# A change to a kernel

A Trainium2 kernel in raw Bass. Each change is traced through the code before it is run; then its result is given, and at the end why.

## The inputs

From the reference program:

~~~python
kernel_name = 'mk_decoder_preln_d1_seqx_r4_a886c4'
~~~

The reference program's inputs, by name, type and shape:

~~~text
x: float32 [4, 1024, 256]
ctx_1024: float32 [4, 77, 256]
L0_attn_WQ: float32 [256, 256]
L0_attn_WK: float32 [256, 256]
L0_attn_WO: float32 [256, 256]
L0_attn_Winv: float32 [256, 256]
L0_attn_U_b: float32 [256, 64]
L0_attn_V_b: float32 [256, 64]
L0_attn_W_b: float32 [256, 64]
L0_attn_bias_b: float32 [256]
L0_attn_U_t: float32 [256, 64]
L0_attn_V_t: float32 [256, 64]
L0_attn_W_t: float32 [256, 64]
L0_attn_X_t: float32 [256, 64]
L0_attn_bias_t: float32 [256]
L0_attn_alpha_bi: float32 []
L0_attn_alpha_tri: float32 []
L0_xattn_q_w: float32 [256, 256]
L0_xattn_k_w: float32 [256, 256]
L0_xattn_norm_w: float32 [256]
L0_xattn_gate_w: float32 [256, 256]
L0_xattn_gate_b: float32 [256]
L0_ffn_w_gate: float32 [704, 256]
L0_ffn_w_up: float32 [704, 256]
L0_ffn_w_down: float32 [256, 704]
~~~

## The kernel

This version passes the check below. Parts that the changes do not touch are left out, as marked.

~~~python
from contextlib import ExitStack
import concourse.bass as bass
from concourse import mybir
F32 = mybir.dt.float32
F32R = mybir.dt.float32r
BF16 = mybir.dt.bfloat16
I32 = mybir.dt.int32
ALU = mybir.AluOpType
ACT = mybir.ActivationFunctionType
AX = mybir.AxisListType
P = 128
LN_EPS = 1e-5
RMS_EPS = 1e-6
QBLOCK = 16
FP4_TOP = 6.0
SCALE_FLOOR = 1e-12
TIE_DOWN = 1.0 + 2.0 ** -22
EXPONENT_BITS = 0x7F800000
ROUNDER = 1.5 * 2.0 ** 22
MASKED = -1.0e30
START = 1
def decoder_layer(nc, x, ctx_in, WQ, WK, WO, Winv, U_b, V_b, W_b, bias_b, U_t, V_t, W_t, X_t, bias_t,
                  alpha_bi, alpha_tri, q_w, k_w, norm_w, gate_w, gate_b, w_gate, w_up, w_down, out):
    B, S, D = x.shape
    C = ctx_in.shape[1]
    R = U_b.shape[1]
    I = w_gate.shape[0]
    KD = D // P
    TPB = S // P
    NT = B * TPB
    HALF = TPB // 2
    HTOK = HALF * P
    KI = -(-I // P)
    ILAST = I - (KI - 1) * P
    CH = I // 2
    XB = D // QBLOCK
    HB = I // QBLOCK
    CTX0 = P - C
    SCALE = float(D) ** -0.5
    assert D == 2 * P and HTOK == 512 and R == 64 and CH <= 512 and C <= P and CH % QBLOCK == 0
    chunks = [[list(range(c, min(c + 4, i + 2))) for c in range(0, i + 2, 4)] for i in range(TPB)]
    chunk0 = [sum(len(c) for c in chunks[:i]) for i in range(TPB + 1)]
    CPB = chunk0[TPB]
    with ExitStack() as ctx:
        def sb(name, shape, dt=F32):
            return ctx.enter_context(nc.sbuf_tensor(name, shape, dt))
        def sem(name):
            return ctx.enter_context(nc.semaphore(name))
# ... lines 49 to 53 left out
        inv_count = sb("inv_count", [P, TPB])
# ... lines 55 to 70 left out
        gate_row = sb("gate_row", [P, D])
        ctx_rows = sb("ctx_rows", [C, B, D])
        inner = sb("inner", [P, KD, 2 * R])
        gwT = sb("gwT", [P, KD, D])
        proj_w = sb("proj_w", [P, KD, 6 * R])
        out_w1 = sb("out_w1", [P, D])
        out_w2 = sb("out_w2", [R + 1, D])
        att_w = sb("att_w", [P, KD, D])
        ctxT = sb("ctxT", [P, KD, B * C])
        ctx_keys = sb("ctx_keys", [P, KD, B * C])
        X = sb("X", [P, NT, D])
# ... lines 82 to 90 left out
        bi = sb("bi", [P, S])
        tri = sb("tri", [R + 1, S])
        st2 = sb("st2", [P, HALF, 6])
        mv2 = sb("mv2", [P, TPB, 2])
        sm = sb("sm", [P, 8, TPB])
        nrm = sb("nrm", [P, HALF, D])
        nT = sb("nT", [P, KD, S])
        tT = sb("tT", [P, KD, S])
        V = sb("V", [P, TPB, D])
        hid = sb("hid", [P, TPB, D])
        gz = sb("gz", [P, 2, D])
# ... lines 102 to 115 left out
        RAW = 2 * KI * D + KD * I
        RPB = RAW // B
        RBLK = RPB // QBLOCK
# ... lines 119 to 147 left out
        ps = ctx.enter_context(nc.psum_tensor("ps", [P, 8, 512], F32))
        flat = ps[:, :, :].rearrange("p b n -> p (b n)")
        w_in = [sem(f"w_in{k}") for k in range(6)]
# ... lines 151 to 158 left out
        s_proj, s_used, s_z, s_tri0, s_tri = (sem(n) for n in ("proj", "proj_used", "zE_ready", "tri0_ready", "tri_ready"))
        s_y, s_x1, s_st2, s_mv2, s_fac, s_fc = (sem(n) for n in ("y_ready", "x1_ready", "st2_s", "mv2_s", "factors", "factor_steps"))
        s_n, s_hid, s_v, s_base, s_t2, s_nT, s_tt, s_tT = (sem(n) for n in ("n_ready", "hid_ready", "V_ready", "base_ready", "t2", "nT_ready", "tt", "tT_ready"))
        s_g, s_gz, s_th = (sem(n) for n in ("gate_ready", "gz_ready", "th_ready"))
        s_S, s_mx, s_nb, s_exp, s_pt, s_pT, s_pv = (sem(n) for n in ("logits", "max_s", "nbias_s", "exp_done", "pt", "pT_ready", "pv"))
# ... lines 164 to 179 left out
        def rows(w):
            return w.rearrange("(j p) n -> p j n", p=P)
# ... lines 182 to 184 left out
            def load(k, *pairs):
                for dst, src in pairs:
                    sp.dma_start(dst, src, allow_slow_non_contiguous=len(src.shape) == 2 and src.shape[1] <= KD).then_inc(w_in[k], 16)
# ... lines 188 to 211 left out
        def _(pool):
# ... lines 213 to 215 left out
            def after(ins):
                ins.then_inc(s_pc, 1)
                steps[0] += 1
                pool.wait_ge(s_pc, steps[0])
# ... lines 220 to 233 left out
            def rstd_half(q, h):
                c = slice(h * HALF, (h + 1) * HALF)
                pool.wait_ge(s_mv1, q + 1)
                g.tensor_tensor(rstd1[:, c], mv[:, c, 1], powers[:, 0, 0:HALF], ALU.add).then_inc(s_ve1, 1)
                pool.wait_ge(s_ve1, q + 1)
                g.tensor_tensor(rstd1[:, c], rstd1[:, c], powers[:, 2, 0:HALF], ALU.pow).then_inc(s_rs1, 1)
            def z_half(q, h):
                pool.wait_ge(s_used, 5 * q + 4)
                if h or not isinstance(q, int) or q:
                    pool.wait_ge(s_tri, q)
                g.tensor_tensor(zE[:], scanE[:], inv_row[:, h * HTOK:(h + 1) * HTOK],
                                ALU.mult).then_inc(s_z, 1)
            def factors_half(b, h):
                q = b * 2 + h
                c = slice(h * HALF, (h + 1) * HALF)
                pool.wait_ge(s_mv2, q + 1)
                var = mv2[:, c, 1]
                seq = [
                    (sm[:, 0, c], var, powers[:, 0, 0:HALF], ALU.add),
                    (sm[:, 1, c], sm[:, 0, c], powers[:, 2, 0:HALF], ALU.pow),
                    (sm[:, 2, c], sm[:, 1, c], sm[:, 1, c], ALU.mult),
                    (sm[:, 3, c], sm[:, 2, c], var, ALU.mult),
                    (sm[:, 4, c], sm[:, 3, c], powers[:, 1, 0:HALF], ALU.add),
                    (sm[:, 5, c], sm[:, 4, c], powers[:, 2, 0:HALF], ALU.pow),
                    (sm[:, 6, c], sm[:, 4, c], powers[:, 3, 0:HALF], ALU.pow),
                    (sm[:, 7, c], sm[:, 1, c], sm[:, 5, c], ALU.mult),
                ]
                for k, (o, a, w, op) in enumerate(seq):
                    g.tensor_tensor(o, a, w, op).then_inc(s_fc, 1)
                    pool.wait_ge(s_fc, q * len(seq) + (k + 1))
                g.sem_inc(s_fac, 1)
            def values_half(b, h):
                q = b * 2 + h
                pool.wait_ge(s_n, q + 1)
                pool.wait_ge(s_pv, START + b * TPB)
                for i in range(h * HALF, (h + 1) * HALF):
                    last = g.tensor_tensor(V[:, i, :], nrm[:, i % HALF, :], norm_row[:], ALU.mult)
                last.then_inc(s_v, 1)
                pool.wait_ge(s_hid, q + 1)
                for i in range(h * HALF, (h + 1) * HALF):
                    last = g.tensor_tensor(X[:, b * TPB + i, :], X[:, b * TPB + i, :], hid[:, i, :], ALU.add)
                last.then_inc(s_base, 1)
            def wait_apart(col, sem_, value):
                pool.wait_ge(sem_, value)
                g.tensor_tensor(pool_carrier[:, col:col + 1], powers[:, 0, 0:1], powers[:, 1, 0:1], ALU.add)
            def raw_quarter(b):
                part = raw[:, bass.ds(b * RPB, RPB)] if not isinstance(b, int) else raw[:, b * RPB:(b + 1) * RPB]
                blk = part.rearrange("p (b k) -> p b k", k=QBLOCK)
                wide = lambda k: wsc[:, k, :].unsqueeze(2).broadcast_to([P, RBLK, QBLOCK])
                wait_apart(0, s_wsc, b + 1)
                g.tensor_tensor(blk, blk, wide(3), ALU.mult).then_inc(s_wy, 1)
                wait_apart(1, s_wm, b + 1)
                g.tensor_tensor(part, part, wm[:], ALU.add).then_inc(s_ws, 1)
                wait_apart(2, s_ws, b * 2 + 1)
                g.tensor_tensor(part, part, wm[:], ALU.subtract).then_inc(s_ws, 1)
                wait_apart(3, s_ws, b * 2 + 2)
                g.tensor_tensor(blk, blk, wide(1), ALU.mult).then_inc(s_wq, 1)
            def batch(b, more):
                for h in range(2):
                    factors_half(b, h)
                    if h == 0:
                        pool.wait_ge(w_in[3], 16 * 6)
                    values_half(b, h)
                if more:
                    for h in range(2):
                        rstd_half(b * 2 + (2 + h), h)
                        z_half(b * 2 + (2 + h), h)
                raw_quarter(b)
            pool.wait_ge(prep_v, 1)
            for h in range(2):
                rstd_half(h, h)
                z_half(h, h)
            with pool.Fori(0, B - 1) as b:
                batch(b, True)
            batch(B - 1, False)
            pool.wait_ge(s_mv3, NT)
            g.tensor_tensor(rstd3[:, 0, :], mv3[:, :, 1], powers[:, 0, :], ALU.add).then_inc(s_r3, 1)
            pool.wait_ge(s_r3, 1)
            g.tensor_tensor(rstd3[:, 0, :], rstd3[:, 0, :], powers[:, 2, :], ALU.pow).then_inc(s_r3, 1)
            def round_x(m):
                pool.wait_ge(s_xm, m + 1)
                g.tensor_tensor(xy, xy, xm, ALU.add).then_inc(s_xa, 1)
                pool.wait_ge(s_xa, m + 1)
                g.tensor_tensor(xy, xy, xm, ALU.subtract).then_inc(s_xr, 1)
                pool.wait_ge(s_xr, m + 1)
                if not (isinstance(m, int) and m == 0):
                    pool.wait_ge(s_t3, m)
                g.tensor_tensor(xq.rearrange("p (b k) -> p b k", k=QBLOCK), xy.rearrange("p (b k) -> p b k", k=QBLOCK),
                                xs[:, 1, :].unsqueeze(2).broadcast_to([P, XB, QBLOCK]), ALU.mult).then_inc(s_xq, 1)
            def round_h(n):
                pool.wait_ge(s_hm, n + 1)
                if not (isinstance(n, int) and n == 0):
                    pool.wait_ge(s_hq, n)
                g.tensor_tensor(ht, hy, hm, ALU.add).then_inc(s_ht, 1)
                pool.wait_ge(s_ht, n + 1)
                g.tensor_tensor(ht, ht, hm, ALU.subtract).then_inc(s_hr, 1)
            round_x(0)
# ... lines 331 to 339 left out
        def _(act):
            a = nc.scalar
            for s_ in (s_exp, s_pT, s_hqT):
                a.sem_inc(s_, START)
            def xnT_half(q, h):
                for j in range(2):
                    act.wait_ge(s_t1, q * 2 + (j + 1))
                    act.wait_ge(s_proj, q * 5)
                    a.activation(xnT[:, :, j * 2 * P:(j + 1) * 2 * P],
                                 ps[:, 6 + j, :].rearrange("p (k n) -> p k n", k=KD), ACT.Copy).then_inc(s_xnT, 1)
            def nT_pair(b, j):
                act.wait_ge(s_t2, START + b * 4 + (j + 1))
                a.activation(nT[:, :, j * 2 * P:(j + 1) * 2 * P],
                             ps[:, 4 + j % 2, :].rearrange("p (k n) -> p k n", k=KD), ACT.Copy).then_inc(s_nT, 1)
            def tT_half(b, h):
                for m in range(KD):
                    act.wait_ge(s_tt, b * 4 + (h * 2 + m + 1))
                    a.activation(tT[:, m, h * HTOK:(h + 1) * HTOK], ps[:, m, :], ACT.Copy).then_inc(s_tT, 1)
            def gate_tile(b, i):
                act.wait_ge(s_gz, b * TPB + (i + 1))
                a.activation(th[:, i, :], gz[:, i % 2, :], ACT.Tanh, scale=0.5).then_inc(s_th, 1)
            def exp_tile(b, i):
                n = b * TPB + i
                act.wait_ge(s_nb, n + 1)
                if i >= 2:
                    act.wait_ge(s_pt, b * CPB + chunk0[i - 1])
                L = (i + 2) * P
                a.activation(prob[:, i % 2, CTX0:L], flat[:, CTX0:L], ACT.Exp, bias=nbias[:, i:i + 1],
                             scale=SCALE, accum_out=rsum[:, i:i + 1]).then_inc(s_exp, 1)
            def turn_tile(b, i):
                if i >= 2:
                    act.wait_ge(s_pv, START + b * TPB + (i - 1))
                for c, blocks in enumerate(chunks[i]):
                    k = chunk0[i] + c
                    act.wait_ge(s_pt, b * CPB + (k + 1))
                    bank, m0, m = 3 + k % 2, blocks[0], len(blocks)
                    if m0 == 0:
                        a.activation(probT[0:C, i % 2, 0, :], ps[0:C, bank, 0:P], ACT.Copy)
                        last = a.activation(probT[:, i % 2, 1:m, :], ps[:, bank, P:m * P], ACT.Copy)
                    else:
                        last = a.activation(probT[:, i % 2, m0:m0 + m, :], ps[:, bank, 0:m * P], ACT.Copy)
                    last.then_inc(s_pT, 1)
            def batch(b, more):
                nT_pair(b, 0)
                nT_pair(b, 1)
                tT_half(b, 0)
                for i in range(HALF):
                    gate_tile(b, i)
                nT_pair(b, 2)
                nT_pair(b, 3)
                tT_half(b, 1)
                for i in range(HALF, TPB):
                    gate_tile(b, i)
                for i in range(TPB + 1):
                    if i < TPB:
                        exp_tile(b, i)
                    if i:
                        turn_tile(b, i - 1)
                    if more and i in (0, 2):
                        xnT_half(b * 2 + (2 + i // 2), i // 2)
            act.wait_ge(prep_mm, 2)
            a.activation(woT, ps[:, 1, :].rearrange("p (j n) -> p j n", j=KD), ACT.Copy).then_inc(prep_ev, 1)
            act.wait_ge(prep_mm, 3)
            a.activation(gwT[:], ps[:, 2, :].rearrange("p (j n) -> p j n", j=KD), ACT.Copy).then_inc(prep_ev, 1)
            act.wait_ge(prep_mm, 6)
            a.activation(ctxT[:, 0, :], ps[:, 5, 0:B * C], ACT.Copy)
            a.activation(ctxT[:, 1, :], ps[:, 6, 0:B * C], ACT.Copy).then_inc(prep_ev, 1)
            act.wait_ge(prep_mm, 7)
            for m in range(KD):
# ... lines 409 to 411 left out
            a.activation(out_w1[:], ps[:, 2, 0:D], ACT.Copy)
            a.activation(out_w2[:], ps[0:R + 1, 3, 0:D], ACT.Copy).then_inc(prep_ev, 1)
            act.wait_ge(prep_mm, 9)
            for m in range(KD):
# ... lines 416 to 432 left out
            def norm3(m, u):
                act.wait_ge(s_neg, 1)
                if m not in (0, 1) if isinstance(m, int) else True:
                    act.wait_ge(s_xy, m - 1)
                at = (lambda k: rstd3[:, k, m:m + 1]) if isinstance(m, int) else (lambda k: rstd3[:, k, bass.ds(m, 1)])
                a.activation(xh[u], X[:, m, :], ACT.Identity, bias=at(1), scale=at(0)).then_inc(s_xh, 1)
            def x_high(m, u):
                act.wait_ge(s_t3, m + 1)
                a.activation(xq_h[:, u, :, :], ps[:, 4, 0:KD * P].rearrange("p (k n) -> p k n", k=KD),
                             ACT.Copy).then_inc(s_xqT, 1)
            def down_turn(n):
                act.wait_ge(s_th2, n + 1)
                act.wait_ge(s_dn, START + n)
                a.activation(hqT[:, 0:4, :], ps[:, 5, :].rearrange("p (k n) -> p k n", n=P), ACT.Copy)
                a.activation(hqT[:, 4, :], ps[:, 6, 0:P], ACT.Copy)
                a.activation(hqT[0:ILAST, 5, :], ps[0:ILAST, 6, P:2 * P], ACT.Copy).then_inc(s_hqT, 1)
            def silu(n, c, first=False):
                act.wait_ge(s_gu, n * 2 + (c + 1))
                if not first:
                    act.wait_ge(s_h, n * 2 - (1 - c))
                a.activation(sg[:, c * CH:(c + 1) * CH], ps[:, c, 0:CH], ACT.Silu).then_inc(s_sg, 1)
# ... lines 454 to 478 left out
        def _(pe):
# ... lines 480 to 534 left out
            last.then_inc(prep_mm, 1)
            def t1_half(q, h):
                pe.wait_ge(s_xn, q + 1)
                pe.wait_ge(s_used, q * 5)
                for j in range(2):
                    for k in range(KD):
                        for t in range(2):
                            last = turn(ps[:, 6 + j, (k * 2 + t) * P:(k * 2 + t + 1) * P],
                                        xn[:, j * 2 + t, k * P:(k + 1) * P], ident[:])
                    last.then_inc(s_t1, 1)
            def proj_half(q, h):
                tiles = [(P, lambda k: proj_w[:, k, 0:2 * R]), (P, lambda k: proj_w[:, k, 2 * R:4 * R]),
                         (R, lambda k: proj_w[:, k, 4 * R:5 * R]), (R, lambda k: xt[:, k, :]),
                         (R, lambda k: proj_w[:, k, 5 * R:6 * R])]
                pe.wait_ge(s_xnT, q * 2 + 2)
                for t, (m, w_) in enumerate(tiles):
                    if t >= 2:
                        pe.wait_ge(s_used, q * 5 + (t - 1))
                    for k in range(KD):
                        last = mm(ps[0:m, 6 + t % 2, :], w_(k), xnT[:, k, :], start=(k == 0), stop=(k == KD - 1))
                    last.then_inc(s_proj, 1)
            def y_tile(b, i):
                if i == 0:
                    pe.wait_ge(s_tri, b * 2 + 2)
                    pe.wait_ge(s_exp, START + b * TPB)
                    pe.wait_ge(s_pT, START + b * CPB)
                if i >= 4:
                    pe.wait_ge(s_x1, b * TPB + (i - 3))
                c = slice(i * P, (i + 1) * P)
                mm(ps[:, i % 4, 0:D], bi[:, c], out_w1[:], start=True, stop=False)
                mm(ps[:, i % 4, 0:D], tri[:, c], out_w2[:], start=False, stop=True).then_inc(s_y, 1)
            def t2_pair(b, j):
                pe.wait_ge(s_n, b * 2 + (j // 2 + 1))
                if j == 1:
                    pe.wait_ge(s_d, START + b * TPB)
                if j >= 2:
                    pe.wait_ge(s_nT, b * 4 + (j - 1))
                for k in range(KD):
                    for t in range(2):
                        last = turn(ps[:, 4 + j % 2, (k * 2 + t) * P:(k * 2 + t + 1) * P],
                                    nrm[:, (j * 2 + t) % HALF, k * P:(k + 1) * P], ident[:])
                last.then_inc(s_t2, 1)
            def tt_half(b, h):
                pe.wait_ge(s_nT, b * 4 + (h * 2 + 2))
                if h == 0:
                    pe.wait_ge(s_x1, b * TPB + 6)
                else:
                    pe.wait_ge(s_tT, b * 4 + 2)
                for m in range(KD):
                    for k in range(KD):
                        last = mm(ps[:, m, :], att_w[:, k, m * P:(m + 1) * P], nT[:, k, h * HTOK:(h + 1) * HTOK],
                                  start=(k == 0), stop=(k == KD - 1))
                    last.then_inc(s_tt, 1)
            def gate_tile(b, i):
                if i < 2:
                    pe.wait_ge(s_x1, b * TPB + TPB)
                else:
                    pe.wait_ge(s_gz, b * TPB + (i - 1))
                for k in range(KD):
                    last = mm(ps[:, 2 + i % 2, 0:D], nT[:, k, i * P:(i + 1) * P], gwT[:, k, :],
                              start=(k == 0), stop=(k == KD - 1))
                last.then_inc(s_g, 1)
            def logits_tile(b, i):
                if i == 0:
                    pe.wait_ge(s_tT, b * 4 + 4)
                    pe.wait_ge(s_gz, b * TPB + TPB)
                else:
                    pe.wait_ge(s_exp, START + b * TPB + i)
                q = slice(i * P, (i + 1) * P)
                L = (i + 2) * P
                for k in range(KD):
                    mm(flat[:, CTX0:P], nT[:, k, q], ctx_keys[:, k, bass.ds(b * C, C)] if not isinstance(b, int) else
                       ctx_keys[:, k, b * C:(b + 1) * C], start=(k == 0), stop=(k == KD - 1))
                for lo in range(P, L, 512) if False else [v for v in (P, 512, 1024) if v < L]:
                    hi = min(L, (lo // 512 + 1) * 512)
                    diag = hi == L
                    for k in range(KD):
                        last = mm(flat[:, lo:hi], tT[:, k, q], nT[:, k, lo - P:hi - P], start=(k == 0),
                                  stop=(k == KD - 1 and not diag), skip_group_check=diag)
                    if diag:
                        last = mm(flat[:, L - P:L], ident16[:], causal[:], start=False, stop=True,
                                  skip_group_check=True)
                last.then_inc(s_S, 1)
            def turn_tile(b, i):
                pe.wait_ge(s_exp, START + b * TPB + (i + 1))
                for c, blocks in enumerate(chunks[i]):
                    k = chunk0[i] + c
                    if k >= 2:
                        pe.wait_ge(s_pT, START + b * CPB + (k - 1))
                    for s_, m in enumerate(blocks):
                        if m == 0:
                            last = turn(ps[0:C, 3 + k % 2, 0:P], prob[:, i % 2, CTX0:P], ident[:])
                        else:
                            last = turn(ps[:, 3 + k % 2, s_ * P:(s_ + 1) * P], prob[:, i % 2, m * P:(m + 1) * P], ident[:])
                    last.then_inc(s_pt, 1)
            def pv_tile(b, i):
                if i:
                    pe.wait_ge(s_d, START + b * TPB + i)
                else:
                    pe.wait_ge(s_nT, b * 4 + 4)
                    pe.wait_ge(s_v, START + b * 2 + 2)
                pe.wait_ge(s_pT, START + b * CPB + chunk0[i + 1])
                crow = ctx_rows[:, b, :]
                mm(ps[:, 5, 0:D], probT[0:C, i % 2, 0, :], crow, start=True, stop=False)
                for m in range(1, i + 2):
                    last = mm(ps[:, 5, 0:D], probT[:, i % 2, m, :], V[:, m - 1, :], start=False, stop=(m == i + 1))
                last.then_inc(s_pv, 1)
            def batch(b, more):
                for i in range(HALF):
                    y_tile(b, i)
                t2_pair(b, 0)
                t2_pair(b, 1)
                for i in range(HALF, TPB):
                    y_tile(b, i)
                tt_half(b, 0)
                for i in range(HALF):
                    gate_tile(b, i)
                t2_pair(b, 2)
                t2_pair(b, 3)
                tt_half(b, 1)
                for i in range(HALF, TPB):
                    gate_tile(b, i)
                for i in range(TPB + 1):
                    if i < TPB:
                        logits_tile(b, i)
                    if more and i < 4:
                        (t1_half if i % 2 == 0 else proj_half)(b * 2 + (2 + i // 2), i // 2)
                    if i:
                        turn_tile(b, i - 1)
                        pv_tile(b, i - 1)
            pe.wait_ge(prep_ev, 6)
            for h in range(2):
                t1_half(h, h)
                proj_half(h, h)
            with pe.Fori(0, B - 1) as b:
                batch(b, True)
            batch(B - 1, False)
            for t in range(2 * KD):
# ... lines 673 to 699 left out
            def x_turn(m, first=False):
                pe.wait_ge(s_xq, m + 1)
                if not first:
                    pe.wait_ge(s_lo, m)
                for k in range(KD):
                    last = turn(ps[:, 4, k * P:(k + 1) * P], xq[:, k * P:(k + 1) * P], ident[:])
                last.then_inc(s_t3, 1)
# ... lines 707 to 718 left out
            def h_turn(n, first=False):
                pe.wait_ge(s_hq, n + 1)
                if not first:
                    pe.wait_ge(s_hqT, START + n)
                for k in range(KI):
                    cols = P if k < KI - 1 else ILAST
                    last = turn(ps[0:cols, 5 + k // 4, (k % 4) * P:(k % 4 + 1) * P], hq[:, k * P:k * P + cols], ident[:])
                last.then_inc(s_th2, 1)
            def down(n):
                pe.wait_ge(s_hqT, START + n + 1)
                pe.wait_ge(s_y3, START + n)
                for k in range(KI):
                    rows_ = P if k < KI - 1 else ILAST
                    last = mm(ps[:, 7, 0:D], hqT[0:rows_, k, :], wdT[0:rows_, k, :], start=(k == 0), stop=(k == KI - 1))
                last.then_inc(s_dn, 1)
# ... lines 734 to 758 left out
        def _(ve):
# ... lines 760 to 789 left out
            def wait_apart(sem_, value):
                ve.wait_ge(sem_, value)
                v.memset(carrier[:, carried[0]:carried[0] + 1], 0.0)
                carried[0] += 1
            def norm1_half(b, q, h):
                wait_apart(x_in, b * 16 + 16)
                c0 = h * HALF
                for i in range(c0, c0 + HALF):
                    last = v.bn_stats(st[:, i, :], X[:, b * TPB + i, :])
                last.then_inc(s_st1, 1)
                wait_apart(s_st1, q + 1)
                for i in range(c0, c0 + HALF):
                    last = v.bn_aggr(mv[:, i, :], st[:, i, :])
                last.then_inc(s_mv1, 1)
            def xn_half(b, q, h):
                ve.wait_ge(s_rs1, q + 1)
                ve.wait_ge(s_t1, q * 2)
                for i in range(h * HALF, (h + 1) * HALF):
                    last = v.tensor_scalar(xn[:, i % HALF, :], X[:, b * TPB + i, :], mv[:, i, 0:1], rstd1[:, i:i + 1],
                                           ALU.subtract, ALU.mult)
                last.then_inc(s_xn, 1)
            def sums_half(b, q, h):
                c = slice(h * HTOK, (h + 1) * HTOK)
                def scan(o, part, bank, k):
                    ve.wait_ge(s_proj, q * 5 + k)
                    start = o[:, HTOK - 1:HTOK] if h else 0.0
                    v.tensor_tensor_scan(o[:, :], ones[part, :].broadcast_to([part.stop, HTOK]), ps[part, bank, :], start, ALU.mult,
                                         ALU.add).then_inc(s_used, 1)
                scan(scanA[:, :], slice(0, P), 6, 1)
                ve.wait_ge(s_proj, q * 5 + 2)
                ve.wait_ge(s_used, q * 5 + 1)
                ve.wait_ge(s_y, b * TPB)
                v.tensor_tensor(bi[:, c], scanA[:], ps[:, 7, :], ALU.mult).then_inc(s_used, 1)
                scan(scanD[:, :], slice(0, R), 6, 3)
                if h or not isinstance(q, int) or q:
                    ve.wait_ge(s_z, q)
                scan(scanE[:, :], slice(0, R), 7, 4)
                ve.wait_ge(s_proj, q * 5 + 5)
                v.tensor_tensor(tri0, scanD[:], ps[0:R, 6, :], ALU.mult).then_inc(s_used, 1)
                ve.wait_ge(s_used, q * 5 + 5)
                ve.wait_ge(s_z, q + 1)
                v.tensor_tensor(tri[0:R, c], tri0, zE[:], ALU.mult).then_inc(s_tri, 1)
            def x1_half(b, h):
                q = b * 2 + h
                for i in range(h * HALF, (h + 1) * HALF):
                    n = b * TPB + i
                    ve.wait_ge(s_y, n + 1)
                    v.scalar_tensor_tensor(X[:, n, :], ps[:, i % 4, 0:D], inv_count[:, i:i + 1], X[:, n, :],
                                           ALU.mult, ALU.add).then_inc(s_x1, 1)
                    if i > h * HALF:
                        wait_apart(s_x1, n)
                        v.bn_stats(st2[:, i % HALF - 1, :], X[:, n - 1, :])
                wait_apart(s_x1, b * TPB + (h + 1) * HALF)
                v.bn_stats(st2[:, HALF - 1, :], X[:, b * TPB + ((h + 1) * HALF - 1), :]).then_inc(s_st2, 1)
                wait_apart(s_st2, q + 1)
                for i in range(h * HALF, (h + 1) * HALF):
                    last = v.bn_aggr(mv2[:, i, :], st2[:, i % HALF, :])
                last.then_inc(s_mv2, 1)
            def norm2_half(b, h):
                q = b * 2 + h
                ve.wait_ge(s_fac, q + 1)
                ve.wait_ge(s_t2, START + q * 2)
                ve.wait_ge(s_v, START + q)
                for i in range(h * HALF, (h + 1) * HALF):
                    last = v.tensor_scalar(nrm[:, i % HALF, :], X[:, b * TPB + i, :], mv2[:, i, 0:1], sm[:, 7, i:i + 1],
                                           ALU.subtract, ALU.mult)
                last.then_inc(s_n, 1)
                for i in range(h * HALF, (h + 1) * HALF):
                    last = v.tensor_scalar(hid[:, i, :], X[:, b * TPB + i, :], mv2[:, i, 0:1], sm[:, 1, i:i + 1],
                                           ALU.subtract, ALU.mult)
                last.then_inc(s_hid, 1)
            def gate_tile(b, i):
                ve.wait_ge(s_g, b * TPB + (i + 1))
                if i >= 2:
                    ve.wait_ge(s_th, b * TPB + (i - 1))
                v.scalar_tensor_tensor(gz[:, i % 2, :], ps[:, 2 + i % 2, 0:D], sm[:, 6, i:i + 1], gate_row[:],
                                       ALU.mult, ALU.add).then_inc(s_gz, 1)
            def max_tile(b, i):
                n = b * TPB + i
                ve.wait_ge(s_S, n + 1)
                v.tensor_reduce(mx[:, i:i + 1], flat[:, CTX0:(i + 2) * P], AX.X, ALU.max).then_inc(s_mx, 1)
                ve.wait_ge(s_mx, n + 1)
                v.tensor_scalar(nbias[:, i:i + 1], mx[:, i:i + 1], -SCALE, None, ALU.mult).then_inc(s_nb, 1)
            def mix_tile(b, i):
                n = b * TPB + i
                ve.wait_ge(s_exp, START + n + 1)
                v.reciprocal(rinv[:, i:i + 1], rsum[:, i:i + 1]).then_inc(s_ri, 1)
                ve.wait_ge(s_ri, n + 1)
                ve.wait_ge(s_pv, START + n + 1)
                v.scalar_tensor_tensor(dmix[:, 0, :], ps[:, 5, 0:D], rinv[:, i:i + 1], hid[:, i, :], ALU.mult,
                                       ALU.subtract).then_inc(s_d, 1)
                ve.wait_ge(s_d, START + n + 1)
                ve.wait_ge(s_th, n + 1)
                v.scalar_tensor_tensor(dmix[:, 1, :], th[:, i, :], 1.0, dmix[:, 0, :], ALU.add,
                                       ALU.mult).then_inc(s_e, 1)
                ve.wait_ge(s_e, n + 1)
                ve.wait_ge(s_base, b * 2 + (i // HALF + 1))
                v.scalar_tensor_tensor(X[:, n, :], dmix[:, 1, :], 0.5, X[:, n, :], ALU.mult, ALU.add).then_inc(s_x2, 1)
                wait_apart(s_x2, n + 1)
                v.bn_stats(st3[:], X[:, n, :]).then_inc(s_st3, 1)
                wait_apart(s_st3, n + 1)
                v.bn_aggr(mv3_tile[:], st3[:]).then_inc(s_ag3, 1)
                ve.wait_ge(s_ag3, n + 1)
                v.tensor_copy(mv3[:, n, :], mv3_tile[:]).then_inc(s_mv3, 1)
            def raw_scales(b):
                part = raw[:, bass.ds(b * RPB, RPB)] if not isinstance(b, int) else raw[:, b * RPB:(b + 1) * RPB]
                ve.wait_ge(w_in[5], 16 * 5)
                v.tensor_reduce(wsc[:, 0, :], part.rearrange("p (b k) -> p b k", k=QBLOCK), AX.X, ALU.max,
                                apply_absolute_value=True).then_inc(s_wchain, 1)
                ve.wait_ge(s_wchain, b * 3 + 1)
                v.tensor_scalar(wsc[:, 1, :], wsc[:, 0, :], 1.0 / FP4_TOP, SCALE_FLOOR, ALU.mult, ALU.max)
                v.tensor_scalar(wsc[:, 2, :], wsc[:, 0, :], TIE_DOWN / FP4_TOP, SCALE_FLOOR, ALU.mult,
                                ALU.max).then_inc(s_wchain, 1)
                ve.wait_ge(s_wchain, b * 3 + 2)
                v.reciprocal(wsc[:, 3, :], wsc[:, 2, :]).then_inc(s_wsc, 1)
            def raw_rounder(b):
                part = raw[:, bass.ds(b * RPB, RPB)] if not isinstance(b, int) else raw[:, b * RPB:(b + 1) * RPB]
                ve.wait_ge(s_wy, b + 1)
                v.tensor_scalar(wm[:].bitcast(I32), part.bitcast(I32), EXPONENT_BITS, None,
                                ALU.bitwise_and).then_inc(s_wchain, 1)
                ve.wait_ge(s_wchain, b * 3 + 3)
                v.tensor_scalar(wm[:], wm[:], 1.0, ROUNDER, ALU.max, ALU.mult).then_inc(s_wm, 1)
            def batch(b, more):
                x1_half(b, 0)
                norm2_half(b, 0)
                x1_half(b, 1)
                for i in range(HALF):
                    gate_tile(b, i)
                norm2_half(b, 1)
                for i in range(HALF, TPB):
                    gate_tile(b, i)
                for i in range(TPB + 1):
                    if i < TPB:
                        max_tile(b, i)
                    if more and i < 4:
                        q, h = b * 2 + (2 + i // 2), i // 2
                        if i % 2 == 0:
                            norm1_half(b + 1, q, h)
                            xn_half(b + 1, q, h)
                        else:
                            sums_half(b + 1, q, h)
                    if i:
                        mix_tile(b, i - 1)
                    if i == 4:
                        raw_scales(b)
                    if i == 6:
                        raw_rounder(b)
            for h in range(2):
                norm1_half(0, h, h)
                xn_half(0, h, h)
                sums_half(0, h, h)
            with ve.Fori(0, B - 1) as b:
                batch(b, True)
            batch(B - 1, False)
            ve.wait_ge(s_r3, 2)
# ... lines 945 to 954 left out
            XSTEPS, HSTEPS = 4, 4
            def x_max(m, u):
                ve.wait_ge(s_xh, m + 1)
                v.tensor_reduce(xs[:, 0, :], blk(xh[u]), AX.X, ALU.max, apply_absolute_value=True).then_inc(s_xc, 1)
            def x_scales(m):
                ve.wait_ge(s_xc, m * XSTEPS + 1)
                if not (isinstance(m, int) and m == 0):
                    ve.wait_ge(s_xq, m)
                v.tensor_scalar(xs[:, 1, :], xs[:, 0, :], 1.0 / FP4_TOP, SCALE_FLOOR, ALU.mult, ALU.max)
                v.tensor_scalar(xs[:, 2, :], xs[:, 0, :], TIE_DOWN / FP4_TOP, SCALE_FLOOR, ALU.mult, ALU.max).then_inc(s_xc, 1)
            def x_inverse(m):
                ve.wait_ge(s_xc, m * XSTEPS + 2)
                v.reciprocal(xs[:, 3, :], xs[:, 2, :]).then_inc(s_xc, 1)
            def x_scaled(m, u):
                ve.wait_ge(s_xc, m * XSTEPS + 3)
                v.tensor_tensor(blk(xy), blk(xh[u]), wide(xs[:, 3, :], XB), ALU.mult).then_inc(s_xy, 1)
            def x_exponent(m):
                ve.wait_ge(s_xy, m + 1)
                v.tensor_scalar(xm.bitcast(I32), xy.bitcast(I32), EXPONENT_BITS, None, ALU.bitwise_and).then_inc(s_xc, 1)
            def x_rounder(m):
                ve.wait_ge(s_xc, m * XSTEPS + 4)
                v.tensor_scalar(xm, xm, 1.0, ROUNDER, ALU.max, ALU.mult).then_inc(s_xm, 1)
            def x_low(m, u):
                ve.wait_ge(s_xqT, m + 1)
                v.tensor_tensor(xq_l[:, u, :, :], ps[:, 4, 0:KD * P].rearrange("p (k n) -> p k n", k=KD),
                                xq_h[:, u, :, :].bitcast(F32), ALU.subtract).then_inc(s_lo, 1)
            def h_chunk(n, c):
                ve.wait_ge(s_sg, n * 2 + (c + 1))
                v.tensor_tensor(hh[:, c * CH:(c + 1) * CH], sg[:, c * CH:(c + 1) * CH], ps[:, 2 + c, 0:CH],
                                ALU.mult).then_inc(s_h, 1)
            def h_max(n):
                ve.wait_ge(s_h, n * 2 + 2)
                v.tensor_reduce(hs[:, 0, :], blk(hh), AX.X, ALU.max, apply_absolute_value=True).then_inc(s_hc, 1)
            def h_scales(n, row):
                ve.wait_ge(s_hc, n * HSTEPS + 1)
                v.tensor_scalar(hs[:, row, :], hs[:, 0, :], 1.0 / FP4_TOP, SCALE_FLOOR, ALU.mult, ALU.max)
                v.tensor_scalar(hs[:, 2, :], hs[:, 0, :], TIE_DOWN / FP4_TOP, SCALE_FLOOR, ALU.mult, ALU.max).then_inc(s_hc, 1)
            def h_inverse(n):
                ve.wait_ge(s_hc, n * HSTEPS + 2)
                v.reciprocal(hs[:, 3, :], hs[:, 2, :]).then_inc(s_hc, 1)
            def h_scaled(n, first):
                ve.wait_ge(s_hc, n * HSTEPS + 3)
                if not first:
                    ve.wait_ge(s_ht, n)
                v.tensor_tensor(blk(hy), blk(hh), wide(hs[:, 3, :], HB), ALU.mult).then_inc(s_hy, 1)
            def h_exponent(n, first):
                ve.wait_ge(s_hy, n + 1)
                if not first:
                    ve.wait_ge(s_hr, n)
                v.tensor_scalar(hm.bitcast(I32), hy.bitcast(I32), EXPONENT_BITS, None, ALU.bitwise_and).then_inc(s_hc, 1)
            def h_rounder(n):
                ve.wait_ge(s_hc, n * HSTEPS + 4)
                v.tensor_scalar(hm, hm, 1.0, ROUNDER, ALU.max, ALU.mult).then_inc(s_hm, 1)
            def h_rescaled(n, row, first=False):
                ve.wait_ge(s_hr, n + 1)
                if not first:
                    ve.wait_ge(s_th2, n)
                v.tensor_tensor(blk(hq), blk(ht), wide(hs[:, row, :], HB), ALU.mult).then_inc(s_hq, 1)
            def last_sum(n):
                ve.wait_ge(s_dn, START + n + 1)
                v.tensor_tensor(X[:, n, :], ps[:, 7, 0:D], X[:, n, :], ALU.add).then_inc(s_y3, 1)
# ... lines 1016 to 1061 left out
_INS = ['x', 'ctx_1024', 'L0_attn_WQ', 'L0_attn_WK', 'L0_attn_WO', 'L0_attn_Winv', 'L0_attn_U_b', 'L0_attn_V_b',
# ... lines 1063 to 1065 left out
def kernel(**inputs):
# ... lines 1067 to 1072 left out
    for name in _INS:
# ... lines 1074 to 1077 left out
        args.append(nc.dram_tensor(f"in_{name}_dram", a.shape, _mybir.dt.from_np(a.dtype), kind="ExternalInput").ap())
    shape = tuple(inputs["x"].shape)
    args.append(nc.dram_tensor("out_0_dram", shape, _mybir.dt.float32, kind="ExternalOutput").ap())
# ... lines 1081 to 1084 left out
~~~

## The check

Each version is built for the chip and then run in the instruction-level simulator with its race detector on. The run must end, and the outputs must be finite and agree with the reference within bounds. A version can fail by a data race, a semaphore race, a deadlock, NaN or inf, wrong values, a read of memory that it has not written, or a refusal by the build. The simulator fills memory that was never written with NaN and refuses most reads of bytes that still belong to an earlier tile.

## Change 1, to the kernel above

~~~diff
--- before.py
+++ after.py
@@ -41,6 +41,7 @@
     chunks = [[list(range(c, min(c + 4, i + 2))) for c in range(0, i + 2, 4)] for i in range(TPB)]
     chunk0 = [sum(len(c) for c in chunks[:i]) for i in range(TPB + 1)]
     CPB = chunk0[TPB]
+    GATES = [[0], [1], [2], [3], [4, 5], [6, 7], [], [], []]
     with ExitStack() as ctx:
         def sb(name, shape, dt=F32):
             return ctx.enter_context(nc.sbuf_tensor(name, shape, dt))
@@ -289,20 +290,24 @@
                 wait_apart(3, s_ws, b * 2 + 2)
                 g.tensor_tensor(blk, blk, wide(1), ALU.mult).then_inc(s_wq, 1)
             def batch(b, more):
-                for h in range(2):
-                    factors_half(b, h)
-                    if h == 0:
-                        pool.wait_ge(w_in[3], 16 * 6)
-                    values_half(b, h)
+                factors_half(b, 1)
+                values_half(b, 1)
                 if more:
-                    for h in range(2):
-                        rstd_half(b * 2 + (2 + h), h)
-                        z_half(b * 2 + (2 + h), h)
+                    rstd_half(b * 2 + 2, 0)
+                    z_half(b * 2 + 2, 0)
+                    rstd_half(b * 2 + 3, 1)
                 raw_quarter(b)
+                if more:
+                    z_half(b * 2 + 3, 1)
+                    factors_half(b + 1, 0)
+                    values_half(b + 1, 0)
             pool.wait_ge(prep_v, 1)
             for h in range(2):
                 rstd_half(h, h)
                 z_half(h, h)
+            factors_half(0, 0)
+            pool.wait_ge(w_in[3], 16 * 6)
+            values_half(0, 0)
             with pool.Fori(0, B - 1) as b:
                 batch(b, True)
             batch(B - 1, False)
@@ -350,11 +355,11 @@
             def nT_pair(b, j):
                 act.wait_ge(s_t2, START + b * 4 + (j + 1))
                 a.activation(nT[:, :, j * 2 * P:(j + 1) * 2 * P],
-                             ps[:, 4 + j % 2, :].rearrange("p (k n) -> p k n", k=KD), ACT.Copy).then_inc(s_nT, 1)
+                             ps[:, 4 + j, :].rearrange("p (k n) -> p k n", k=KD), ACT.Copy).then_inc(s_nT, 1)
             def tT_half(b, h):
                 for m in range(KD):
                     act.wait_ge(s_tt, b * 4 + (h * 2 + m + 1))
-                    a.activation(tT[:, m, h * HTOK:(h + 1) * HTOK], ps[:, m, :], ACT.Copy).then_inc(s_tT, 1)
+                    a.activation(tT[:, m, h * HTOK:(h + 1) * HTOK], ps[:, 6 * h + m, :], ACT.Copy).then_inc(s_tT, 1)
             def gate_tile(b, i):
                 act.wait_ge(s_gz, b * TPB + (i + 1))
                 a.activation(th[:, i, :], gz[:, i % 2, :], ACT.Tanh, scale=0.5).then_inc(s_th, 1)
@@ -383,20 +388,20 @@
                 nT_pair(b, 0)
                 nT_pair(b, 1)
                 tT_half(b, 0)
-                for i in range(HALF):
-                    gate_tile(b, i)
-                nT_pair(b, 2)
-                nT_pair(b, 3)
-                tT_half(b, 1)
-                for i in range(HALF, TPB):
-                    gate_tile(b, i)
                 for i in range(TPB + 1):
                     if i < TPB:
                         exp_tile(b, i)
+                    if i == 1:
+                        nT_pair(b, 2)
+                        nT_pair(b, 3)
+                    if i == 2:
+                        tT_half(b, 1)
+                    if more and i in (3, 5):
+                        xnT_half(b * 2 + (2 + (i - 3) // 2), (i - 3) // 2)
                     if i:
                         turn_tile(b, i - 1)
-                    if more and i in (0, 2):
-                        xnT_half(b * 2 + (2 + i // 2), i // 2)
+                    for t in GATES[i]:
+                        gate_tile(b, t)
             act.wait_ge(prep_mm, 2)
             a.activation(woT, ps[:, 1, :].rearrange("p (j n) -> p j n", j=KD), ACT.Copy).then_inc(prep_ev, 1)
             act.wait_ge(prep_mm, 3)
@@ -535,7 +540,10 @@
             last.then_inc(prep_mm, 1)
             def t1_half(q, h):
                 pe.wait_ge(s_xn, q + 1)
-                pe.wait_ge(s_used, q * 5)
+                if h:
+                    pe.wait_ge(s_used, q * 5)
+                elif not isinstance(q, int):
+                    pe.wait_ge(s_tT, q * 2)
                 for j in range(2):
                     for k in range(KD):
                         for t in range(2):
@@ -553,59 +561,59 @@
                     for k in range(KD):
                         last = mm(ps[0:m, 6 + t % 2, :], w_(k), xnT[:, k, :], start=(k == 0), stop=(k == KD - 1))
                     last.then_inc(s_proj, 1)
-            def y_tile(b, i):
-                if i == 0:
-                    pe.wait_ge(s_tri, b * 2 + 2)
-                    pe.wait_ge(s_exp, START + b * TPB)
-                    pe.wait_ge(s_pT, START + b * CPB)
-                if i >= 4:
-                    pe.wait_ge(s_x1, b * TPB + (i - 3))
-                c = slice(i * P, (i + 1) * P)
-                mm(ps[:, i % 4, 0:D], bi[:, c], out_w1[:], start=True, stop=False)
-                mm(ps[:, i % 4, 0:D], tri[:, c], out_w2[:], start=False, stop=True).then_inc(s_y, 1)
+            def y_half(b, h):
+                pe.wait_ge(s_tri, b * 2 + (h + 1))
+                if h == 0:
+                    pe.wait_ge(s_used, b * 10 + 10)
+                else:
+                    pe.wait_ge(s_x1, b * TPB + HALF)
+                for i in range(h * HALF, (h + 1) * HALF):
+                    c = slice(i * P, (i + 1) * P)
+                    o = ps[:, 6 + i % HALF // 2, (i % 2) * D:(i % 2 + 1) * D]
+                    mm(o, bi[:, c], out_w1[:], start=True, stop=False)
+                    mm(o, tri[:, c], out_w2[:], start=False, stop=True).then_inc(s_y, 1)
             def t2_pair(b, j):
                 pe.wait_ge(s_n, b * 2 + (j // 2 + 1))
+                if j == 0:
+                    pe.wait_ge(s_pT, START + b * CPB)
                 if j == 1:
                     pe.wait_ge(s_d, START + b * TPB)
-                if j >= 2:
-                    pe.wait_ge(s_nT, b * 4 + (j - 1))
                 for k in range(KD):
                     for t in range(2):
-                        last = turn(ps[:, 4 + j % 2, (k * 2 + t) * P:(k * 2 + t + 1) * P],
+                        last = turn(ps[:, 4 + j, (k * 2 + t) * P:(k * 2 + t + 1) * P],
                                     nrm[:, (j * 2 + t) % HALF, k * P:(k + 1) * P], ident[:])
                 last.then_inc(s_t2, 1)
             def tt_half(b, h):
                 pe.wait_ge(s_nT, b * 4 + (h * 2 + 2))
                 if h == 0:
-                    pe.wait_ge(s_x1, b * TPB + 6)
-                else:
-                    pe.wait_ge(s_tT, b * 4 + 2)
+                    pe.wait_ge(s_exp, START + b * TPB)
                 for m in range(KD):
                     for k in range(KD):
-                        last = mm(ps[:, m, :], att_w[:, k, m * P:(m + 1) * P], nT[:, k, h * HTOK:(h + 1) * HTOK],
+                        last = mm(ps[:, 6 * h + m, :], att_w[:, k, m * P:(m + 1) * P], nT[:, k, h * HTOK:(h + 1) * HTOK],
                                   start=(k == 0), stop=(k == KD - 1))
                     last.then_inc(s_tt, 1)
             def gate_tile(b, i):
-                if i < 2:
-                    pe.wait_ge(s_x1, b * TPB + TPB)
-                else:
+                if i >= 2:
                     pe.wait_ge(s_gz, b * TPB + (i - 1))
                 for k in range(KD):
-                    last = mm(ps[:, 2 + i % 2, 0:D], nT[:, k, i * P:(i + 1) * P], gwT[:, k, :],
+                    last = mm(ps[:, 2, (i % 2) * D:(i % 2 + 1) * D], nT[:, k, i * P:(i + 1) * P], gwT[:, k, :],
                               start=(k == 0), stop=(k == KD - 1))
                 last.then_inc(s_g, 1)
             def logits_tile(b, i):
                 if i == 0:
-                    pe.wait_ge(s_tT, b * 4 + 4)
-                    pe.wait_ge(s_gz, b * TPB + TPB)
+                    pe.wait_ge(s_tT, b * 4 + 2)
                 else:
                     pe.wait_ge(s_exp, START + b * TPB + i)
+                if i == HALF:
+                    pe.wait_ge(s_tT, b * 4 + 4)
+                if i == TPB - 1:
+                    pe.wait_ge(s_gz, b * TPB + TPB)
                 q = slice(i * P, (i + 1) * P)
                 L = (i + 2) * P
                 for k in range(KD):
                     mm(flat[:, CTX0:P], nT[:, k, q], ctx_keys[:, k, bass.ds(b * C, C)] if not isinstance(b, int) else
                        ctx_keys[:, k, b * C:(b + 1) * C], start=(k == 0), stop=(k == KD - 1))
-                for lo in range(P, L, 512) if False else [v for v in (P, 512, 1024) if v < L]:
+                for lo in [v for v in (P, 512, 1024) if v < L]:
                     hi = min(L, (lo // 512 + 1) * 512)
                     diag = hi == L
                     for k in range(KD):
@@ -630,9 +638,8 @@
             def pv_tile(b, i):
                 if i:
                     pe.wait_ge(s_d, START + b * TPB + i)
-                else:
-                    pe.wait_ge(s_nT, b * 4 + 4)
-                    pe.wait_ge(s_v, START + b * 2 + 2)
+                if i % HALF == 0:
+                    pe.wait_ge(s_v, START + b * 2 + (i // HALF + 1))
                 pe.wait_ge(s_pT, START + b * CPB + chunk0[i + 1])
                 crow = ctx_rows[:, b, :]
                 mm(ps[:, 5, 0:D], probT[0:C, i % 2, 0, :], crow, start=True, stop=False)
@@ -640,25 +647,26 @@
                     last = mm(ps[:, 5, 0:D], probT[:, i % 2, m, :], V[:, m - 1, :], start=False, stop=(m == i + 1))
                 last.then_inc(s_pv, 1)
             def batch(b, more):
-                for i in range(HALF):
-                    y_tile(b, i)
                 t2_pair(b, 0)
                 t2_pair(b, 1)
-                for i in range(HALF, TPB):
-                    y_tile(b, i)
+                y_half(b, 1)
                 tt_half(b, 0)
-                for i in range(HALF):
-                    gate_tile(b, i)
-                t2_pair(b, 2)
-                t2_pair(b, 3)
-                tt_half(b, 1)
-                for i in range(HALF, TPB):
-                    gate_tile(b, i)
                 for i in range(TPB + 1):
                     if i < TPB:
                         logits_tile(b, i)
-                    if more and i < 4:
-                        (t1_half if i % 2 == 0 else proj_half)(b * 2 + (2 + i // 2), i // 2)
+                    if i == 1:
+                        t2_pair(b, 2)
+                        t2_pair(b, 3)
+                    if i == 2:
+                        tt_half(b, 1)
+                    if more and i in (3, 5):
+                        t1_half(b * 2 + (2 + (i - 3) // 2), (i - 3) // 2)
+                    if more and i in (4, 6):
+                        proj_half(b * 2 + (2 + (i - 4) // 2), (i - 4) // 2)
+                    if more and i == 7:
+                        y_half(b + 1, 0)
+                    for t in GATES[i]:
+                        gate_tile(b, t)
                     if i:
                         turn_tile(b, i - 1)
                         pv_tile(b, i - 1)
@@ -666,6 +674,7 @@
             for h in range(2):
                 t1_half(h, h)
                 proj_half(h, h)
+            y_half(0, 0)
             with pe.Fori(0, B - 1) as b:
                 batch(b, True)
             batch(B - 1, False)
@@ -826,6 +835,8 @@
                 scan(scanE[:, :], slice(0, R), 7, 4)
                 ve.wait_ge(s_proj, q * 5 + 5)
                 v.tensor_tensor(tri0, scanD[:], ps[0:R, 6, :], ALU.mult).then_inc(s_used, 1)
+            def tri_half(q, h):
+                c = slice(h * HTOK, (h + 1) * HTOK)
                 ve.wait_ge(s_used, q * 5 + 5)
                 ve.wait_ge(s_z, q + 1)
                 v.tensor_tensor(tri[0:R, c], tri0, zE[:], ALU.mult).then_inc(s_tri, 1)
@@ -834,7 +845,7 @@
                 for i in range(h * HALF, (h + 1) * HALF):
                     n = b * TPB + i
                     ve.wait_ge(s_y, n + 1)
-                    v.scalar_tensor_tensor(X[:, n, :], ps[:, i % 4, 0:D], inv_count[:, i:i + 1], X[:, n, :],
+                    v.scalar_tensor_tensor(X[:, n, :], ps[:, 6 + i % HALF // 2, (i % 2) * D:(i % 2 + 1) * D], inv_count[:, i:i + 1], X[:, n, :],
                                            ALU.mult, ALU.add).then_inc(s_x1, 1)
                     if i > h * HALF:
                         wait_apart(s_x1, n)
@@ -862,7 +873,7 @@
                 ve.wait_ge(s_g, b * TPB + (i + 1))
                 if i >= 2:
                     ve.wait_ge(s_th, b * TPB + (i - 1))
-                v.scalar_tensor_tensor(gz[:, i % 2, :], ps[:, 2 + i % 2, 0:D], sm[:, 6, i:i + 1], gate_row[:],
+                v.scalar_tensor_tensor(gz[:, i % 2, :], ps[:, 2, (i % 2) * D:(i % 2 + 1) * D], sm[:, 6, i:i + 1], gate_row[:],
                                        ALU.mult, ALU.add).then_inc(s_gz, 1)
             def max_tile(b, i):
                 n = b * TPB + i
@@ -910,34 +921,44 @@
                 ve.wait_ge(s_wchain, b * 3 + 3)
                 v.tensor_scalar(wm[:], wm[:], 1.0, ROUNDER, ALU.max, ALU.mult).then_inc(s_wm, 1)
             def batch(b, more):
-                x1_half(b, 0)
-                norm2_half(b, 0)
                 x1_half(b, 1)
-                for i in range(HALF):
-                    gate_tile(b, i)
-                norm2_half(b, 1)
-                for i in range(HALF, TPB):
-                    gate_tile(b, i)
                 for i in range(TPB + 1):
                     if i < TPB:
                         max_tile(b, i)
-                    if more and i < 4:
-                        q, h = b * 2 + (2 + i // 2), i // 2
-                        if i % 2 == 0:
-                            norm1_half(b + 1, q, h)
-                            xn_half(b + 1, q, h)
-                        else:
-                            sums_half(b + 1, q, h)
+                    if i == 1:
+                        norm2_half(b, 1)
+                    if more and i == 1:
+                        norm1_half(b + 1, b * 2 + 2, 0)
+                    if more and i == 2:
+                        xn_half(b + 1, b * 2 + 2, 0)
+                    if more and i in (4, 6):
+                        sums_half(b + 1, b * 2 + (2 + (i - 4) // 2), (i - 4) // 2)
+                    if more and i == 4:
+                        tri_half(b * 2 + 2, 0)
+                        norm1_half(b + 1, b * 2 + 3, 1)
+                    for t in GATES[i]:
+                        gate_tile(b, t)
+                    if i == 4:
+                        raw_scales(b)
                     if i:
                         mix_tile(b, i - 1)
-                    if i == 4:
-                        raw_scales(b)
-                    if i == 6:
+                    if more and i == 4:
+                        xn_half(b + 1, b * 2 + 3, 1)
+                    if i == 5:
                         raw_rounder(b)
+                    if more and i == 6:
+                        tri_half(b * 2 + 3, 1)
+                    if more and i == 7:
+                        x1_half(b + 1, 0)
+                if more:
+                    norm2_half(b + 1, 0)
             for h in range(2):
                 norm1_half(0, h, h)
                 xn_half(0, h, h)
                 sums_half(0, h, h)
+                tri_half(h, h)
+            x1_half(0, 0)
+            norm2_half(0, 0)
             with ve.Fori(0, B - 1) as b:
                 batch(b, True)
             batch(B - 1, False)
~~~

### Trace

1. The diff, hunk by hunk. Constants: D=256, KD=2, HALF=4, TPB=8, S=1024, a bank holds 512 fp32.
- `GATES` spreads gate tiles 0..7 over loop steps 0..5.
- Pool `batch` rotates: `factors_half`/`values_half` of half 0 move to the prologue and to the end of the previous batch.
- ACT `nT_pair` reads bank `4 + j`; `tT_half` reads bank `6*h + m`; the ACT batch interleaves these and the gates with `exp_tile`.
- PE `t1_half` waits `s_tT` for h=0, `s_used` for h=1.
- `y_tile` becomes `y_half`: four tiles in banks 6 and 7, two per bank; waits `s_tri`, `s_used`, `s_x1`.
- `t2_pair` writes bank `4 + j`; `tt_half` bank `6*h + m`; PE `gate_tile` writes halves of bank 2; the waits of `logits_tile` and `pv_tile` move.
- PE batch reordered; `y_half(0, 0)` added to the prologue.
- DVE: `tri_half` split from `sums_half`; `x1_half` reads banks 6/7 in halves; `gate_tile` reads halves of bank 2; batch reordered; `x1_half(0, 0)` and `norm2_half(0, 0)` join the prologue.

2. Build legality. `o` is 256 fp32 columns inside one bank, offsets 0 or 256: legal. Bank indices reach at most 7 (`4 + 3`, `6 + 1`). No new SBUF tensor. Inside `Fori`, `b*10 + 10` and `q*2` are expressions of the kind already used. In `batch(B - 1, False)` `t1_half` is not called, so the `isinstance` branch skips the wait only in the prologue. Nothing here invites refusal.

3. Does the prologue deadlock?
- PE: `t1_half(0,0)` waits `s_xn>=1`, `proj_half(0,0)`, `t1_half(1,1)` waits `s_xn>=2`, `s_used>=5`, `proj_half(1,1)`.
- DVE: `sums_half(0,0,0)` raises `s_used` to 5; `tri_half(0,0)` waits `s_z>=1`, given by Pool `z_half(0,0)` after `s_used>=4`. `s_tri` becomes 1.
- h=1: `z_half(1,1)` waits `s_used>=9`, `s_tri>=1`. `sums_half(0,1,1)` waits `s_y >= b*TPB = 0`. `s_used` ends at 10 and `s_tri` at 2.
- `y_half(0,0)` waits `s_tri>=1` and `s_used>=10`; both arrive without anything from `y_half`.
The prologue runs through, and the wait on `s_used>=10` keeps the y matmuls off banks 6/7 until the scans have read them.

4. The y outputs by hand, `6 + i % HALF // 2`:
- i=0: bank 6, columns 0:256
- i=1: bank 6, columns 256:512
- i=2: bank 7, columns 0:256
- i=3: bank 7, columns 256:512
Written-bits: tile 1's `start=True` clears the bits of bank 6 after tile 0's group has finished, since the Trainium skill (PSUM — Partial Sum Buffer) states that matmuls start and complete in program order and that only bits, not data, are cleared. Tile 0's values survive.

5. Are the DVE reads of those banks ordered against the PE writes? In `y_half` each tile ends with `.then_inc(s_y, 1)` and the loop has no wait between tiles. In `x1_half`, i=0, n=0: `ve.wait_ge(s_y, n + 1)` passes at `s_y=1`, and `scalar_tensor_tensor` reads `ps[:, 6, 0:256]`. At that moment PE issues the two matmuls of i=1 into `ps[:, 6, 256:512]`, all 128 partitions. DVE has no wait for `s_y>=2` before this read, and PE has no wait on `s_x1` before i=1; its only waits for h=0 stand ahead of the loop. DVE reaches `x1_half(0,0)` directly after `tri_half(1,1)`, at about the time PE starts `y_half(0,0)`, so the two accesses are close in time as well. The Trainium skill (PSUM — Partial Sum Buffer) states that two engines on one bank and quadrant collide even at disjoint columns, and that guarding must be by bank. The old code gave each tile its own bank `i % 4` with a `s_x1` wait for reuse. Tiles 2 and 3 repeat the pattern in bank 7. This is an unordered PE write against a DVE read in one bank, already in the prologue.

6. The gate bank. Step i=0 of batch 0: PE `gate_tile(0,0)` writes `ps[:, 2, 0:256]`, increments `s_g` to 1. Step i=1: PE `gate_tile(0,1)` writes `ps[:, 2, 256:512]` with no `s_gz` wait as i<2. The earlier PE wait in `logits_tile(0,1)` is `s_exp >= START+1`; exp 0 follows `max_tile(0,0)`, which precedes DVE `gate_tile(0,0)`, so it does not cover that read. `t2_pair(0,2)` waits `s_n>=2`, from `norm2_half(0,1)` at DVE step 1, after `gate_tile(0,0)` in DVE program order; that pair may be covered. Tile 2 waits `s_gz>=1` only, while DVE reads tile 1 in the same bank; `tt_half(0,1)` waits only on ACT. At step 4, tiles 4 and 5 are issued together: tile 5 waits `s_gz>=4` (tile 3 read) and writes bank 2 while DVE reads tile 4 from it. A second bank conflict, later than step 5.

7. Batch 0, progress check.
- `t2_pair(0,0)` waits `s_n>=1` from `norm2_half(0,0)`, which waits `s_fac>=1` from the prologue `factors_half(0,0)`; the starting values of `s_t2`, `s_v`, `s_d`, `s_pv` are set in lines left out.
- `y_half(0,1)` waits `s_tri>=2`, `s_x1>=4`: banks 6/7 were read by then.
- `norm2_half(0,1)` waits `s_t2>=START+2`, `s_v>=START+1`, `s_fac>=2`; all come from earlier work.
- `t2_pair(0,2)` writes bank 6 after `s_n>=2`, which follows `x1_half(0,1)`: closed.
- `pv_tile(0,0)` writes bank 5 after `s_pT`, raised on ACT after `nT_pair(0,1)` read bank 5, not by that read's own semaphore; `tt_half(0,0)` waited `s_nT>=2` earlier on PE, which closes it. The same wait covers bank 4 for the later turns.
- `logits_tile(0,0)` writes banks 0 after `s_tT>=2`: closed.
- `tt_half(0,1)` waits `s_nT>=4` before banks 6/7; `t1_half(2,0)` waits `s_tT>=4`. Both closed.

8. Later steps with `more`. `norm1_half(1,2,0)` at step 1, Pool `rstd_half(2,0)` after `values_half(0,1)`, `xn_half` at 2, `t1_half` at 3, ACT `xnT_half` at 3, `proj_half` and `sums_half` at 4, `z_half(2,0)`, `tri_half(2,0)`. `sums_half` waits `s_y >= 8`, met. `raw_quarter` needs `raw_scales` (step 4) and `raw_rounder` (step 5), ahead of `z_half(3,1)` and `tri_half(3,1)` at step 6. `mix_tile(b,i-1)` needs `s_th` of gate i-1, issued at an earlier step. `values_half(1,0)` waits `s_pv >= START+8` and `s_n>=3`, both at batch end. No cycle appears. `factors_half(1,0)` overwrites `sm[:, :, 0:4]` after `s_mv2>=3`, past all gate reads on DVE.

9. Weighing. No build refusal and no deadlock show in the printed lines. The first fault met is in the prologue: DVE's read of `ps[:, 6, 0:256]` after `s_y>=1` against PE's matmuls into `ps[:, 6, 256:512]`, with no semaphore between them on any schedule. The gate tiles sharing bank 2 are second. The check counts a PSUM bank conflict as a data race, so the forecast is failure by a data race; a pass would need the detector to track PSUM by byte only.

Verdict before the run: it fails with a data race (chance of passing: 8 in 100).

### Result

The version failed with a data race.

~~~text
PsumBankConflict: PSUM bank conflict (core 0): DVE READ(ps) and the earlier PE WRITE(ps) both use PSUM bank 6, partitions 0-31, and nothing orders them: the earlier instruction is PE instruction #100 and engine DVE is only synchronized with PE instructions through #98.
Prior Instruction I-1179 :  PE Matmult out=[dt.float32@ps_set+3328:[[4096, 128], [1, 256]]] in=[dt.float32@out_w2_set:[[256, 65], [1, 256]], dt.float32@tri_set+128:[[1024, 65], [1, 128]]] start_tensor_calc=False stop_tensor_calc=True tile_size=(128, 128) tile_position=(0, 0)  update:S[y_ready]++1
Current Instruction I-2520 : DVE TensorScalarPtr wait:S[y_ready]>=1 out=[dt.float32@X_set:[[8192, 128], [1, 256]]] in=[dt.float32@ps_set+3072:[[4096, 128], [1, 256]], dt.float32@inv_count_set:[[8, 128], [1, 1]], dt.float32@X_set:[[8192, 128], [1, 256]]] op0=AluOpType.mult reverse0=False op1=AluOpType.add reverse1=False apply_transpose=False is_tensor_scalar_addr=False is_scalar_tensor_tensor=True is_tensor_tensor_scan=False negate_second_output=False  update:S[x1_ready]++1
~~~

## Trying a fix

Step 5 found this. DVE's read of ps at 3072 (bank 6, tile 0) waits for y_ready 1; PE's write at 3328 is tile 1, in the same bank, and PE is synchronized only through #98 of #100. A repair must finish each bank's pair before reading; step 6's gate tiles can have the previous tile read before the next write.

~~~diff
--- before.py
+++ after.py
@@ -594,6 +594,6 @@
                     last.then_inc(s_tt, 1)
             def gate_tile(b, i):
-                if i >= 2:
-                    pe.wait_ge(s_gz, b * TPB + (i - 1))
+                if i:
+                    pe.wait_ge(s_gz, b * TPB + i)
                 for k in range(KD):
                     last = mm(ps[:, 2, (i % 2) * D:(i % 2 + 1) * D], nT[:, k, i * P:(i + 1) * P], gwT[:, k, :],
@@ -845,5 +845,5 @@
                 for i in range(h * HALF, (h + 1) * HALF):
                     n = b * TPB + i
-                    ve.wait_ge(s_y, n + 1)
+                    ve.wait_ge(s_y, n + (2 - i % 2))
                     v.scalar_tensor_tensor(X[:, n, :], ps[:, 6 + i % HALF // 2, (i % 2) * D:(i % 2 + 1) * D], inv_count[:, i:i + 1], X[:, n, :],
                                            ALU.mult, ALU.add).then_inc(s_x1, 1)
~~~

Even y tiles now wait for both writes to their bank; PE then writes only the other bank before its next `s_x1` wait. Each gate write follows the previous gate read, and gate 0 is covered by the earlier waits on `s_gz` and `s_exp`. The stronger gate waits need only DVE and ACT work issued earlier, gates 4 to 7 included, so no cycle appears. The remaining risk is a hidden fault in the reordered loop or left-out tail. Chance of passing: 84 in 100.

The patched version passed the check.

The pass confirms that the combined waits cure the fault; neither hunk ran alone, nor did a chip run it. Given up: overlap within a y pair, and a gate write with the previous gate read. "PE is synchronized": it is DVE. "Must finish" is too strong: a PE wait on `s_x1` before the second tile would also order them. It would not fit where `y_half(b + 1, 0)` and DVE's `x1_half(b + 1, 0)` now stand, though. Where those calls stand, DVE reaches `x1_half(b + 1, 0)` only after `mix_tile(b, 6)`, which waits for `pv_tile(b, 6)`, later on PE, so the wait would deadlock. "Only DVE and ACT work" is also false: in the loop the wait of gate 5 needs DVE's gate 4, which follows `tri_half(b * 2 + 2, 0)`, and that waits for Pool's `z_half`. No cycle comes of it. "Only the other bank" fails for `h=1`: `t2_pair` rewrites bank 6, behind `s_n`.

## Why change 1 failed

The rule is in the message and in the Trainium skill, "PSUM — Partial Sum Buffer": two engines on one bank and quadrant collide even at disjoint columns. The earlier kernel was protected by one bank per tile within a group of four, `ps[:, i % 4, 0:D]`. By that page a chip raises `PSUM_COLLISION` and the read can return wrong data when the accesses overlap (not run).

The trace in hindsight. Step 5 decided it, with the bank and the pair that the message names.

Step 7 left the starting values of `s_t2`, `s_v`, `s_d` and `s_pv` to lines left out; the verdict did not rest on them. The result settles step 9's doubt: the detector does not track PSUM by byte only, since it reports two engines on one bank and quadrant at disjoint columns. The second fault, bank 2 in step 6, was not reached, since the check stopped in the prologue; no run shows it alone. Its first pair, tiles 0 and 1, was already ordered by the `s_n` wait in `t2_pair`. In the patched version each gate write after tile 0 waits on `s_gz` for the previous tile's read.

To carry over. When a change packs two matmul outputs into one PSUM bank on the same quadrant, recount the waits of reader and writer so that each read there is ordered against each PE write there: let the reader wait for both writes, or let the next write wait for the read where that closes no cycle. A per-tile count that was right for one bank per tile is no longer enough.
